# A change to a kernel

A Trainium2 kernel in raw Bass. Each change is traced through the code before it is run; then its result is given, and at the end why.

## The inputs

The reference program's inputs, by name, type and shape:

~~~text
x: float32 [128, 128, 256]
ctx_1024: float32 [128, 128, 256]
mask_1x1xSxS2_ik1: int32 [1, 1, 128, 128]
L0_attn_Wq: float32 [256, 256]
L0_attn_bq: float32 [256]
L0_attn_Wk: float32 [256, 256]
L0_attn_bk: float32 [256]
L0_attn_Wv: float32 [256, 256]
L0_attn_bv: float32 [256]
L0_attn_Wo: float32 [256, 256]
L0_attn_bo: float32 [256]
L0_xattn_wq_w: float32 [256, 256]
L0_xattn_wq_b: float32 [256]
L0_xattn_wk_w: float32 [256, 256]
L0_xattn_wk_b: float32 [256]
L0_xattn_wv_w: float32 [256, 256]
L0_xattn_wv_b: float32 [256]
L0_xattn_wo_w: float32 [256, 256]
L0_xattn_wo_b: float32 [256]
L0_ffn_W_fc: float32 [1024, 256]
L0_ffn_ln_w: float32 [1024]
L0_ffn_ln_b: float32 [1024]
L0_ffn_W_proj: float32 [256, 1024]
~~~

## The kernel

This version passes the check below. Parts that the changes do not touch are left out, as marked.

~~~python
from contextlib import ExitStack
import concourse.bass as bass
from concourse import mybir
F32, F16, BF16, I32 = mybir.dt.float32, mybir.dt.float16, mybir.dt.bfloat16, mybir.dt.int32
ALU = mybir.AluOpType
ACT = mybir.ActivationFunctionType
AX = mybir.AxisListType
P = 128
B, S, D = 128, 128, 256
H = 16
HD = D // H
F = 1024
G = 4
NG = B // G
T = G * S
KT = D // P
FT = F // P
PAIRS = H // 2
HALF = 64
# ... lines 20 to 25 left out
SHIFT = WS * WS
EXP_SCALE = 1.0 / (HD ** 0.5 * SHIFT)
LN_EPS = 1e-5
GAMMA_EPS = 1e-6
# ... lines 30 to 33 left out
SQ, SK, SV, SO, XQ, XK, XV, XO = range(8)
STACK_DMAS = 3 * FT // 2 + 1
# ... lines 36 to 41 stand in the diff
        self.x, self.ctx, self.mask = x, ctx, mask
        self.weights = [sWq, sWk, sWv, sWo, xWq, xWk, xWv, xWo]
        self.qk_biases = [sbq, sbk, xbq, xbk]
        self.v_biases, self.o_biases = [sbv, xbv], [sbo, xbo]
        self.Wfc, self.lnw, self.lnb, self.Wp = Wfc, lnw, lnb, Wp
# ... lines 47 to 54 stand in the diff
        self.s2B = sb("s2B", [P, D])
        self.c2B = sb("c2B", [P, D])
        self.ident = sb("ident", [P, P])
        self.ident16 = sb("ident16", [P, P], F16)
# ... lines 59 to 62 left out
        self.mshift = sb("mshift", [P, 1])
        self.eps = sb("eps", [P, G])
# ... lines 65 to 70 stand in the diff
    sb = lambda name, shape, dt=F32: stack.enter_context(nc.sbuf_tensor(name, shape, dt))
    ps = lambda name, shape, dt=F32: stack.enter_context(nc.psum_tensor(name, shape, dt))
    sem = lambda name: program.enter_context(nc.semaphore(name))
    return sb, ps, sem
def wait(engine, sem, count):
    if not isinstance(count, int) or count > 0:
        engine.wait_ge(sem, count)
# ... lines 78 to 89 stand in the diff
            att.load_first(sp)
            prep.load_weights(sp)
            att.slots(lambda s: att.sync(sp, s), -3, -1)
# ... lines 93 to 98 stand in the diff
            mlp.sync(sp, -1)
            att.slots(lambda s: att.sync(sp, s), LAST, LAST + 2)
            mlp.unrolled(sp, lambda i: mlp.sync(sp, i))
            mlp.await_stores(sp)
# ... lines 103 to 146 left out
        def _(pe):
# ... lines 148 to 151 left out
            prep.turn_ternary(pe, att.even.qk_lo)
            prep.table_products(pe)
            prep.await_tables(pe)
            att.slots(att.tensor, 0, LAST + 2)
# ... lines 156 to 163 stand in the diff
        sb, ps, sem = allocators(nc, stack, program)
        held = sb("held_for_attention", [P, PREPARED])
        fnat = sb("fnat", [P, 2, F * KT])
        neg = sb("neg", [P, F * KT])
        lnb_col = sb("lnb_col", [P, FT])
# ... lines 169 to 172 left out
        thr = sb("thr", [P, 2])
        nthr = sb("nthr", [P, 2])
# ... lines 175 to 179 left out
        wnat = sb("wnat", [P, 8, KT, D])
        wout = sb("wout", [P, 2, KT, D])
# ... lines 182 to 199 stand in the diff
        def load_weights(sp):
            for n, w in enumerate(ORDER):
# ... lines 202 to 208 stand in the diff
                act.dma_start(bcol[:, n], b.rearrange("(m p) -> p m", p=P), allow_slow_non_contiguous=True).then_inc(bias_in, 16)
            for n, b in enumerate(ins.v_biases):
# ... lines 211 to 217 stand in the diff
                nc.gpsimd.memset(t[:, :], 0.0).then_inc(zeroed, 1)
            nc.gpsimd.memset(mhalf[:, :], -0.5).then_inc(zeroed, 1)
# ... lines 220 to 228 left out
            for r in range(2):
                if r:
                    pool.wait_ge(consts, 3)
                nc.gpsimd.affine_select(out=sh.sel[:, :, :], in_=sh.sel[:, :, :], compare_op=ALU.not_equal, fill=SHIFT,
                                        base=-(HALF * r + STEP - 1), pattern=[[-2 * STEP, FT // 2], [-STEP * FT, KT]],
                                        channel_multiplier=1).then_inc(consts, 1)
        def turn_weights(pe):
            pe.wait_ge(consts, 2)
# ... lines 237 to 243 stand in the diff
                elif n == 7:
                    pe.wait_ge(bv_split, 2)
# ... lines 246 to 257 left out
            last.then_inc(bo_mm, 1)
        def weights_high(act):
            for n, w in enumerate(ORDER):
                act.wait_ge(w_T, n + 1)
                nc.scalar.activation(WT[:, w, HI], bank[:, TURN[n], :].rearrange("p (k o) -> p k o", k=KT),
                                     ACT.Copy, scale=WS).then_inc(w_hi, 1)
            act.wait_ge(w_lo, 1)
        def mask_parts(dve):
            dve.wait_ge(mask_in, 16)
# ... lines 267 to 270 left out
            nc.vector.tensor_reduce(cntW[:, :], maskc[:, :], AX.X, ALU.add).then_inc(cnt_done, 1)
            dve.wait_ge(consts, 2)
            for n in range(2):
                half = slice(HALF * n, HALF * (n + 1))
                nc.vector.tensor_copy(maskc2[:, n], maskc[:, half].unsqueeze(1).broadcast_to([P, 2, HALF]))
                nc.vector.tensor_copy(ident2[:, n], ident[:, half].unsqueeze(1).broadcast_to([P, 2, HALF])).then_inc(dup_done, 1)
# ... lines 277 to 279 left out
            return t.rearrange("p (c j s d) -> p c j s d", s=2, j=4, d=HD)[:, :, :, side]
        def weights_low(dve):
# ... lines 282 to 288 stand in the diff
                    for o in range(2):
                        dve.wait_ge(w_in[6 + o], 16)
# ... lines 291 to 293 left out
                        last.then_inc(order_done, 1)
                if n == 6:
                    dve.wait_ge(bv_turned, 1)
                    for c in range(2 * KT):
                        last = nc.vector.tensor_copy(bvB[:, HI, c], bank[:, TURN[7], c:c + 1].broadcast_to([P, P]))
                    last.then_inc(bv_split, 1)
                    dve.wait_ge(bv_split, 1)
                    for c in range(2 * KT):
                        last = nc.vector.tensor_tensor(bvB[:, LO, c], bank[:, TURN[7], c:c + 1].broadcast_to([P, P]), bvB[:, HI, c], ALU.subtract)
                    last.then_inc(bv_split, 1)
                dve.wait_ge(w_hi, n + 1)
                nc.vector.scalar_tensor_tensor(WT[:, w, LO].rearrange("p k o -> p (k o)"), bank[:, TURN[n], :], WS,
                                               WT[:, w, HI].rearrange("p k o -> p (k o)"),
                                               ALU.mult, ALU.subtract).then_inc(w_lo, 1)
            dve.wait_ge(bo_mm, 1)
            nc.vector.scalar_tensor_tensor(boB[:, :, :].rearrange("p n d -> p (n d)"), bank[:, 0, :], 1.0 / WS,
                                           boB[:, :, :].rearrange("p n d -> p (n d)"), ALU.mult, ALU.add).then_inc(bo_done, 1)
        def mask_tables(dve):
# ... lines 312 to 316 left out
            nc.vector.tensor_scalar(mfloor[:, :], cntW[:, :], 0.0, NEG, ALU.is_le, ALU.mult).then_inc(cnt_done, 1)
            for jq in range(4):
                for block in range(BLOCKS):
                    nc.vector.tensor_scalar(cntL[VW * jq:VW * (jq + 1), block:block + 1], cntW[VW * block:VW * (block + 1), :], WS, None,
                                            ALU.mult).then_inc(cnt_done, 1)
            dve.wait_ge(cnt_done, 2)
# ... lines 323 to 328 stand in the diff
                    last = nc.vector.tensor_scalar(to[:, h], bank[:, 4, at:at + S], NEG, None, ALU.mult)
# ... lines 330 to 341 stand in the diff
                dve.wait_ge(neg_done, n + 1)
                nc.vector.scalar_tensor_tensor(fnat[:, n], fnat[:, n], thr[:, n:n + 1], neg[:, :],
                                               ALU.is_gt, ALU.subtract).then_inc(tern_done, 1)
        def ternary_out(dve):
            for kt in range(KT):
                dve.wait_ge(fc_T, kt + 1)
                nc.vector.tensor_copy(wfcT[:, kt].rearrange("p (a h) -> p a h", a=2), bank[:, 2 * kt:2 * kt + 2, :]).then_inc(fc_out, 1)
# ... lines 349 to 357 left out
        def total(pe):
            pe.wait_ge(abs_done, 2)
            pe.wait_ge(bo_done, 1)
            nc.tensor.matmul(bank[:, 0, 0:2], ones[:, :], asum[:, :], start=True, stop=True).then_inc(total_done, 1)
        def turn_ternary(pe, tiles_out):
            fc = fnat[:, 0].rearrange("p (t d) -> p t d", t=FT)
            pj = fnat[:, 1].rearrange("p (t h) -> p t h", t=KT)
            pe.wait_ge(tern_done, 2)
            for kt in range(KT):
                for t in range(FT):
                    last = nc.tensor.transpose(bank[:, 2 * kt + t // 4, (t % 4) * P:(t % 4 + 1) * P],
                                               fc[:, t, kt * P:(kt + 1) * P], ident[:, :])
                last.then_inc(fc_T, 1)
            for half in range(2):
                if half:
                    pe.wait_ge(fc_out, 1)
                else:
                    pe.wait_ge(tiles_out, 4)
                for t in range(4 * half, 4 * half + 4):
                    for m in range(KT):
                        o = (t % 2) * D + m * P
# ... lines 379 to 385 stand in the diff
        def projection_out(act):
            for to in (wpT32, wpT):
                for half in range(2):
                    act.wait_ge(pj_T, half + 1)
# ... lines 390 to 397 stand in the diff
            last.then_inc(lnb_done, 1)
        def tables_out(dve):
            dve.wait_ge(c2_mm, 1)
            for n, to in enumerate((c2B, s2B)):
# ... lines 402 to 404 left out
        def table_products(pe):
            pe.wait_ge(lnb_done, 1)
            pe.wait_ge(fc_out, 2)
            for t in range(FT):
                if t % 4 == 0:
                    pe.wait_ge(pj_out, t // 4 + 1)
                last = nc.tensor.matmul(bank[:, 2, 0:D], lnB[:, t], wpT32[:, t], start=(t == 0), stop=(t == FT - 1))
            last.then_inc(c2_mm, 1)
        def await_tables(pe):
            pe.wait_ge(m_out, 1)
# ... lines 415 to 421 stand in the diff
        prep.table_products, prep.tables, prep.tables_out, prep.await_tables = table_products, tables, tables_out, await_tables
        prep.consts, prep.w_lo, prep.bo_done = consts, w_lo, bo_done
        return prep
class Job:
    def __init__(self, cross, g, n):
        self.cross, self.g, self.n, self.k = cross, g, n, n // 2
        self.wq, self.wk, self.wv, self.wo = range(4 if cross else 0, 8 if cross else 4)
        self.which = 1 if cross else 0
class Chain:
    def __init__(self, name, sb, sem):
# ... lines 432 to 470 left out
        self.exp_done = sem(n + "_exp_done")
        self.pv_done = sem(n + "_pv_done")
# ... lines 473 to 482 left out
def attention(nc, program, ins, sh, x1_dram, x2_dram, prep):
# ... lines 484 to 491 left out
    jobs = [Job(cross, g, n) for n, (cross, g) in enumerate(kinds)]
    crosses = [job for job in jobs if job.cross]
    with ExitStack() as stack:
        sb, ps, sem = allocators(nc, stack, program)
        even_stk = sb("even_stk", [P, 2, 2, FT // 2, KT, T], F16)
        even = Chain("even", sb, sem)
        odd = Chain("odd", sb, sem)
        xn = sb("xn", [P, G, D])
        xs = sb("xs", [P, 2, G, D], F16)
        qk = sb("qk", [P, 4, KT, T], F16)
        odd_stk = sb("odd_stk", [P, 2, 2, FT // 2, KT, T], F16)
        even.stk, odd.stk = even_stk, odd_stk
# ... lines 504 to 516 stand in the diff
        pbank = ps("product_bank", [P, 2, 512])
        primed = sem("primed")
        c_loaded, cs_hi, cs_lo = sem("c_loaded"), sem("cs_hi"), sem("cs_lo")
# ... lines 520 to 525 stand in the diff
            return stored if job.cross else x1_stored
        class Slot:
# ... lines 528 to 537 left out
        def stack_rows(sp, ch, job, block):
# ... lines 539 to 541 left out
            for j in range(FT // 2):
                rows = slice(2 * HD * j, 2 * HD * (j + 1))
                sp.dma_start(ch.stk[block::STEP, ring, :, j], qk[rows, parts]).then_inc(ch.stacked, 16)
            if block == 0:
                blank = ch.stk[2 * STEP - 1::2 * STEP, ring, 1, 0, 0:1].broadcast_to([H, FT, T])
                for first in (STEP - 1, 2 * STEP - 1)[:2 if job.k < 2 else 1]:
                    sp.dma_start(ch.stk[first::2 * STEP, ring, 0].rearrange("p j k t -> p (j k) t"), blank).then_inc(ch.stacked, 16)
        def sp_slot(sp, s):
# ... lines 550 to 586 left out
            def maxima():
                if s.max:
                    sp.wait_ge(a.mT_out, s.max.k + 1)
                    sp.dma_start(a.stk[STEP - 1::2 * STEP, s.max.k % 2, 0].rearrange("p j k t -> p (j k) t"),
                                 a.negmT[:, :].unsqueeze(1).broadcast_to([H, FT, T])).then_inc(a.m_in, 16)
# ... lines 592 to 600 left out
        def pool_slot(pool, s, bias_done=None):
# ... lines 602 to 614 left out
            def residual():
                if s.out:
                    pool.wait_ge(a.op_out, s.out.k + 1)
                    nc.gpsimd.tensor_tensor(xn[:, :, :], xn[:, :, :], a.xb[:, s.out.k % 2], ALU.add).then_inc(a.y_ready, 1)
            def biased():
                if s.norm:
                    if s.out:
                        pool.wait_ge(a.y_ready, s.out.k + 1)
                    if bias_done is not None:
                        pool.wait_ge(bias_done, 1)
                    if s.max:
# ... lines 626 to 631 stand in the diff
                    nc.gpsimd.tensor_tensor(b.ve[:, :], b.mv[:, :, 1], sh.eps[:, :], ALU.add).then_inc(b.var_ready, 1)
                    nc.gpsimd.tensor_tensor(b.nmean[:, :], b.mv[:, :, 0], sh.mone[:, :].broadcast_to([P, G]), ALU.mult).then_inc(b.nmean_ready, 1)
                    pool.wait_ge(b.var_ready, s.mom.k + 1)
                    wait(pool, b.xn_ready, s.mom.k)
                    nc.gpsimd.tensor_tensor(b.rstd[:, :], b.ve[:, :], sh.mhalf[:, :], ALU.pow).then_inc(b.rstd_ready, 1)
                    pool.wait_ge(b.nmean_ready, s.mom.k + 1)
                    pool.wait_ge(b.rstd_ready, s.mom.k + 1)
# ... lines 639 to 644 stand in the diff
            low_outputs(b, s.exp, 0)
            deviations()
        def act_slot(s):
# ... lines 648 to 652 left out
            def tile(n):
                if s.proj:
# ... lines 655 to 657 left out
                    act.activation(qk[:, 1 + n // 2, n % 2], pbank[:, n % 2], ACT.Identity,
                                   bias=sh.bcol[:, 2 * s.proj.which + n // 2, n % 2:n % 2 + 1]).then_inc(b.qk_hi, 1)
            def exps(p):
# ... lines 661 to 670 stand in the diff
                    act.activation(ahl[:, HI, kt], attT[:, kt], ACT.Copy).then_inc(ch.a_hi, 1)
            def normalise(*batches):
# ... lines 673 to 688 left out
            def split_context():
                if s.norm and s.norm.cross:
# ... lines 691 to 693 left out
                    act.activation(xs[:, HI], cin[:, :, :], ACT.Copy).then_inc(cs_hi, 1)
            def products_out():
                if s.out:
# ... lines 697 to 701 left out
                    act.activation(xn[:, :, :].rearrange("p b d -> p (b d)"), pbank[:, :, :].rearrange("p a d -> p (a d)"),
                                   ACT.Copy, scale=1.0 / WS).then_inc(a.op_out, 1)
# ... lines 704 to 740 left out
        def dve_slot(s):
            dve = nc.vector
            a, b = s.a, s.b
            def maximum(m):
                if s.max:
                    dve.wait_ge(a.s_mm, 8 * s.max.k + m + 1)
                    g, eight = divmod(m, 2)
                    dve.tensor_reduce(a.mx[:, g * H:(g + 1) * H].rearrange("p (r e j) -> p r e j", r=2, e=2)[:, :, eight],
                                      sbank[:, :, :].rearrange("p r (j k) -> p r j k", j=4), AX.X, ALU.max).then_inc(a.max_done, 1)
# ... lines 750 to 767 left out
            def outputs(ch, job, qd):
                if job is None:
                    return
                k = job.k
                if qd:
                    dve.wait_ge(ch.ao_ready, 4 * k + qd)
                elif s.out:
                    dve.wait_ge(a.ao_ready, 4 * s.out.k + 4)
                dve.wait_ge(ch.pv_done, 4 * k + qd + 1)
                dve.transpose(obank[:, 1], obank[:, 0]).then_inc(ch.o_turned, 1)
                dve.wait_ge(ch.o_turned, 4 * k + qd + 1)
                o = obank[:, 1].rearrange("p (b t c) -> p b t c", b=G, t=BLOCKS)[:, :, :, 0:HD + 1]
                if job.cross:
                    if qd == 0:
                        dve.wait_ge(ue_ready, 2 * job.g + 2)
                        dve.wait_ge(ecnt_ready, job.g + 1)
                    dve.tensor_tensor(o, o, ue[:, :, :, qd, :].rearrange("p t b c -> p b t c"), ALU.add).then_inc(ch.den_ready, 1)
                    dve.wait_ge(ch.den_ready, 4 * den_jobs(job) + qd + 1)
                num, den = o[:, :, :, 0:HD], o[:, :, :, HD]
                recs = rec[:, qd].rearrange("p (b t) -> p b t", b=G)
                dve.reciprocal(recs, den).then_inc(ch.rec_ready, 1)
                dve.wait_ge(ch.rec_ready, 4 * k + qd + 1)
                kt, side = divmod(qd, 2)
                to = att[:, kt].rearrange("p (b t c) -> p b t c", b=G, t=BLOCKS)[:, :, :, HD * side:HD * (side + 1)]
                dve.tensor_tensor(to, num, recs.unsqueeze(3).broadcast_to([P, G, BLOCKS, HD]), ALU.mult).then_inc(ch.ao_ready, 1)
# ... lines 793 to 796 left out
            def negate():
                if s.max:
                    dve.wait_ge(a.max_done, 8 * s.max.k + 8)
                    if s.max.cross:
                        dve.scalar_tensor_tensor(a.negm[:, :], a.mx[:, :], sh.mfloor[:, :], sh.mshift[:, :].broadcast_to([P, G * H]), ALU.max, ALU.mult).then_inc(a.negm_ready, 1)
                    else:
                        dve.tensor_tensor(a.negm[:, :], a.mx[:, :], sh.mshift[:, :].broadcast_to([P, G * H]), ALU.mult).then_inc(a.negm_ready, 1)
            def masked_arguments():
                if s.max and s.max.cross:
                    dve.wait_ge(m_turned, s.max.g + 1)
                    dve.tensor_scalar(ew[:, :, :, :].rearrange("p t b q -> p (t b q)"), sbank[:, 1, 0:BLOCKS * G * QUADS], 0.0, MASKED * HD ** 0.5, ALU.min, ALU.add).then_inc(earg_ready, 1)
            def moments():
                if s.mom:
# ... lines 810 to 814 left out
                    wait(dve, b.var_ready, s.mom.k)
                    wait(dve, b.nmean_ready, s.mom.k)
# ... lines 817 to 827 left out
            maximum(0)
            tile(1)
            maximum(1)
            maximum(2)
# ... lines 832 to 839 stand in the diff
            maximum(6)
            outputs(b, s.exp, 2)
            maximum(7)
# ... lines 843 to 847 left out
        def pe_slot(s):
            pe = nc.tensor
            a, b = s.a, s.b
            def add_mask(bank, mask):
                for h in range(2):
                    for r in range(2):
                        rows = slice(HALF * r, HALF * (r + 1))
                        pe.matmul(bank[:, r].rearrange("p (b s) -> p b s", b=G), sh.pick[rows, h], mask[rows, h].unsqueeze(1).broadcast_to([HALF, G, S]), start=(h == 0), stop=False, skip_group_check=True)
            def scores(m):
# ... lines 857 to 859 left out
                if m == 0:
                    pe.wait_ge(a.stacked, stacked_by(s.max.k + 1))
                    if s.exp:
                        pe.wait_ge(b.mT_out, s.exp.k + 1)
                        if s.exp.cross:
                            pe.wait_ge(earg_ready, s.exp.g + 1)
# ... lines 866 to 869 left out
                for j in range(4):
                    for r in range(2):
                        rows = slice(HALF * r, HALF * (r + 1))
# ... lines 873 to 875 left out
            def shifted(p):
                if s.exp is None:
                    return
                if p == 0:
                    pe.wait_ge(b.m_in, 16 * (s.exp.k + 1))
                if p:
# ... lines 882 to 899 stand in the diff
                    pe.wait_ge(a.o_turned, 4 * s.out.k + 4)
                for g in range(G):
# ... lines 902 to 908 stand in the diff
                    return
                k = s.proj.k
                if n == 0:
                    pe.wait_ge(b.x_turned, 16 * (k + 1))
                    if s.proj.n == 0:
                        pe.wait_ge(prep.w_lo, 8)
                if n < 2:
                    if s.exp:
                        pe.wait_ge(b.v_ready, 2 * s.exp.k + n + 1)
# ... lines 918 to 973 left out
            def masked_values():
# ... lines 975 to 977 left out
                for block in range(BLOCKS):
                    for jq in range(4):
                        heads = a.vals[:, 0:G * H * VC].rearrange("p (b k s j c) -> p j (b k) s c", b=G, k=KT, s=2, c=VC)[:, jq, :, :, 0:HD]
                        at = block % 2 * D
                        last = pe.matmul(ebank[VW * jq:VW * (jq + 1), block // 2, at:at + D], sh.maskcT[:, VW * block:VW * (block + 1)],
# ... lines 983 to 988 stand in the diff
            tile(2)
            shifted(0)
            scores(1)
            tile(3)
# ... lines 993 to 1008 stand in the diff
            values(0, 1)
# ... lines 1010 to 1017 left out
        def load_context(sp):
            sp.dma_start(cin[:, :, :], ctx_groups[0]).then_inc(c_loaded, 16)
        def await_primed(sp, count):
            sp.wait_ge(primed, count)
        def prime_queries(dve, ch, ring, consts):
            dve.wait_ge(consts, 4)
            dve.tensor_copy(ch.stk[:, ring, 1], sh.sel[:, :, :].unsqueeze(3).broadcast_to([P, FT // 2, KT, T])).then_inc(primed, 1)
# ... lines 1025 to 1027 left out
        part = Program()
        part.slots, part.load_first, part.load_context, part.await_primed = slots, load_first, load_context, await_primed
        part.prime_queries, part.prime_values, part.even, part.odd = prime_queries, prime_values, even, odd
# ... lines 1031 to 1037 stand in the diff
    STEPS = 2 * G
    TURN_BANK = (0, 1, 2, 0, 1, 2, 0, 1)
    with ExitStack() as stack:
        sb, ps, sem = allocators(nc, stack, program)
# ... lines 1042 to 1055 left out
        hrstd = sb("hrstd", [P, 2, G])
        hnmr = sb("hnmr", [P, G])
# ... lines 1058 to 1068 stand in the diff
        xhi_ready, xlo_ready, x_turned = sem("ffn_xhi_ready"), sem("ffn_xlo_ready"), sem("ffn_x_turned")
        h_mm, hid_ready, hstats_done, hmv_ready = sem("h_mm"), sem("hid_ready"), sem("hstats_done"), sem("hmv_ready")
# ... lines 1071 to 1082 left out
        def sp_body(sp, i):
            for half in range(2):
                k = 2 * i + half
                n = k + 1
                if here(n):
                    sp.wait_ge(xlo_ready, n + 1)
                    wait(sp, h_mm, 8 * (n - 1))
# ... lines 1090 to 1163 left out
        def dve_body(i):
# ... lines 1165 to 1172 left out
            for half in range(2):
                k = 2 * i + half
                n, q, f = k + 1, k - 1, k - 2
                for s in range(STEPS):
# ... lines 1177 to 1185 left out
                    if s == 1 and here(f):
                        dve.wait_ge(y_mm, 8 * (f + 1))
                        dve.wait_ge(base_ready, f + 1)
                        for b in range(G):
                            dve.scalar_tensor_tensor(y[:, half, b], ybk[:, b], hrstd[:, half, b:b + 1], y[:, half, b],
                                                     ALU.mult, ALU.add).then_inc(y_ready, 1)
# ... lines 1192 to 1195 left out
                    if s == 1 and here(n):
                        dve.wait_ge(rstd_ready, n + 1)
                        dve.scalar_tensor_tensor(nmr[:, :], mv[:, :, 0], -1.0, rstd[:, :], ALU.mult, ALU.mult).then_inc(nmr_ready, 1)
                    if s == 2 and here(q):
                        dve.wait_ge(hrstd_ready, q + 1)
                        wait(dve, shift_ready, q)
                        dve.scalar_tensor_tensor(hnmr[:, :], hmv[:, 1 - half, :, 0], -1.0, hrstd[:, 1 - half], ALU.mult, ALU.mult).then_inc(hnmr_ready, 1)
                    if here(q):
                        dve.wait_ge(ghi_ready, 8 * q + s + 1)
                        dve.scalar_tensor_tensor(ghl[:, LO, s], tbk[:, TURN_BANK[s]], sh.lnwc[:, s:s + 1], ghl[:, HI, s],
                                                 ALU.mult, ALU.subtract).then_inc(glo_ready, 1)
                    if s > 3 and here(n + 1):
                        if s == 4:
                            dve.wait_ge(loaded[half], 16 * ((n + 1) // 2 + 1) if isinstance(n, int) else 16 * (i + 2))
                        dve.bn_stats(stats[:, s - 4], src[:, half, s - 4]).then_inc(stats_done, 1)
        def pe_body(i):
            pe = nc.tensor
            def second(q, t):
                pe.wait_ge(glo_ready, 8 * q + t + 1)
                for b in range(G):
# ... lines 1216 to 1222 stand in the diff
            for half in range(2):
                k = 2 * i + half
                n, q, f = k + 1, k - 1, k - 2
                for s in range(STEPS):
                    if here(q):
                        if s == 0:
                            pe.wait_ge(hid_ready, 8 * (q + 1))
                        wait(pe, glo_ready, 8 * q + s - (2 if s > 2 else (5 if s == 2 else 1)))
                        for b in range(G):
                            last = pe.transpose(tbk[:, TURN_BANK[s], b * S:(b + 1) * S], hid[:, 1 - half, b, s * P:(s + 1) * P], sh.ident[:, :])
                        last.then_inc(gT_ready, 1)
                    if s == 0 and here(f):
                        second(f, FT - 1)
# ... lines 1236 to 1246 stand in the diff
                        for t in ((), (), (0,), (1,), (2,), (3,), (4,), (5, 6))[s]:
                            second(q, t)
        def load_first(sp):
# ... lines 1250 to 1255 stand in the diff
            for i in range(1, NG // 2 + 1):
                body(i)
# ... lines 1258 to 1260 left out
        part = Program()
        part.steps, part.unrolled, part.load_first, part.await_stores = steps, unrolled, load_first, await_stores
        part.sync, part.gpsimd, part.scalar, part.vector, part.tensor = sp_body, pool_body, act_body, dve_body, pe_body
# ... lines 1264 to 1282 left out
~~~

## The check

Each version is built for the chip and then run in the instruction-level simulator with its race detector on. The run must end, and the outputs must be finite and agree with the reference within bounds. A version can fail by a data race, a semaphore race, a deadlock, NaN or inf, wrong values, a read of memory that it has not written, or a refusal by the build. The simulator fills memory that was never written with NaN and refuses most reads of bytes that still belong to an earlier tile.

## Change 1, to the kernel above

~~~diff
--- before.py
+++ after.py
@@ -36,6 +36,7 @@
 PREPARED = 29600
 LEAD = 6
 CTX_RINGS = 3
+KEPT = (0, 1, 2, 3)
 class Inputs:
     def __init__(self, x, ctx, mask, sWq, sbq, sWk, sbk, sWv, sbv, sWo, sbo,
                  xWq, xbq, xWk, xbk, xWv, xbv, xWo, xbo, Wfc, lnw, lnb, Wp):
@@ -47,8 +48,6 @@
 class Shared:
     def __init__(self, sb):
         self.WT = sb("WT", [P, 8, 2, KT, D], F16)
-        self.wfcT = sb("wfcT", [P, KT, F], F16)
-        self.wpT = sb("wpT", [P, FT, D], F16)
         self.bcol = sb("bcol", [P, 4, KT])
         self.boB = sb("boB", [P, 2, D])
         self.lnwc = sb("lnwc", [P, FT])
@@ -65,6 +64,7 @@
         self.maskB = sb("maskB", [P, 2, S], BF16)
         self.maskBT = sb("maskBT", [P, 2, S], BF16)
         self.maskcT = sb("maskcT", [P, S])
+        self.keepT = sb("keepT", [P, S], I32)
         self.cntL = sb("cntL", [P, BLOCKS])
         self.mfloor = sb("mfloor", [P, 1])
 def allocators(nc, stack, program):
@@ -78,12 +78,14 @@
 def decoder_layer_kernel(nc, ins, out):
     x1_dram = nc.dram_tensor("x1_scratch", (B, S, D), F32, kind="Internal").ap()
     x2_dram = nc.dram_tensor("x2_scratch", (B, S, D), F32, kind="Internal").ap()
+    wfc_dram = nc.dram_tensor("wfc_scratch", (P, KT * F), F16, kind="Internal").ap()
+    wp_dram = nc.dram_tensor("wp_scratch", (P, FT * D), F16, kind="Internal").ap()
     with ExitStack() as stack, nc.Block() as block:
         sb, _, _ = allocators(nc, stack, stack)
         sh = Shared(sb)
-        prep = setup(nc, stack, ins, sh)
+        prep = setup(nc, stack, ins, sh, wfc_dram, wp_dram)
         att = attention(nc, stack, ins, sh, x1_dram, x2_dram, prep)
-        mlp = ffn(nc, stack, sh, x2_dram, out, att)
+        mlp = ffn(nc, stack, sh, x2_dram, out, att, wfc_dram, wp_dram)
         LAST = 2 * NG
         @block.sync
         def _(sp):
@@ -93,6 +95,7 @@
             att.await_primed(sp, 1)
             att.slots(lambda s: att.sync(sp, s), -1, 0)
             att.await_primed(sp, 8)
+            prep.store_made(sp)
             att.load_context(sp)
             att.slots(lambda s: att.sync(sp, s), 0, LAST)
             mlp.load_first(sp)
@@ -156,8 +159,8 @@
             mlp.steps(pe, mlp.tensor)
 class Program:
     pass
-def setup(nc, program, ins, sh):
-    WT, wfcT, wpT, bcol, boB, c2B, s2B = sh.WT, sh.wfcT, sh.wpT, sh.bcol, sh.boB, sh.c2B, sh.s2B
+def setup(nc, program, ins, sh, wfc_dram, wp_dram):
+    WT, bcol, boB, c2B, s2B = sh.WT, sh.bcol, sh.boB, sh.c2B, sh.s2B
     ident, ident16, pick, mhalf = sh.ident, sh.ident16, sh.pick, sh.mhalf
     maskB, maskBT, maskcT, cntL, mfloor = sh.maskB, sh.maskBT, sh.maskcT, sh.cntL, sh.mfloor
     with ExitStack() as stack:
@@ -182,18 +185,20 @@
         wpT32 = wnat[:, 0:4].rearrange("p w k d -> p (w k) d")
         lnB = wnat[:, 4:6].rearrange("p w k (a c) -> p (w k a) c", c=P)
         identO = sb("identO", [P, P])
+        wfcT = sb("wfcT_made", [P, KT, F], F16)
+        wpT = sb("wpT_made", [P, FT, D], F16)
         bank = ps("setup_bank", [P, 8, 512])
         w_in = [sem("w_in%d" % n) for n in range(8)]
-        f_in, bias_in, lnb_in, lnw_in, mask_in = sem("f_in"), sem("bias_in"), sem("lnb_in"), sem("lnw_in"), sem("mask_in")
+        f_in, bias_in, mask_in = sem("f_in"), sem("bias_in"), sem("mask_in")
         zeroed, consts = sem("zeroed"), sem("consts")
         w_T, w_hi, w_lo = sem("w_T"), sem("w_hi"), sem("w_lo")
-        abs_done, total_done, gamma_done, thr_done = sem("abs_done"), sem("total_done"), sem("gamma_done"), sem("thr_done")
+        abs_done, total_done, thr_done = sem("abs_done"), sem("total_done"), sem("thr_done")
         neg_done, tern_done = sem("neg_done"), sem("tern_done")
         fc_T, fc_out, pj_T, pj_out = sem("fc_T"), sem("fc_out"), sem("pj_T"), sem("pj_out")
         lnb_done, c2_mm, c2_done = sem("lnb_done"), sem("c2_mm"), sem("c2_done")
         dup_done, m_mm, m_out = sem("dup_done"), sem("m_mm"), sem("m_out")
         m_done, cnt_done = sem("m_done"), sem("cnt_done")
-        bv_turned, order_done, bv_split, bo_mm, bo_done = sem("bv_turned"), sem("order_done"), sem("bv_split"), sem("bo_mm"), sem("bo_done")
+        made_stored, bv_turned, order_done, bv_split, bo_mm, bo_done = sem("made_stored"), sem("bv_turned"), sem("order_done"), sem("bv_split"), sem("bo_mm"), sem("bo_done")
         ORDER = (SQ, SK, SV, XQ, XK, XV, SO, XO)
         TURN = (6, 7, 0, 1, 2, 3, 4, 5)
         PROJECTION = (6, 0)
@@ -202,7 +207,13 @@
                 sp.dma_start(wnat[:, w], ins.weights[w].rearrange("(m p) i -> p m i", p=P)).then_inc(w_in[n], 16)
             sp.dma_start(fnat[:, 0], ins.Wfc.rearrange("(t p) d -> p t d", p=P)).then_inc(f_in, 16)
             sp.dma_start(fnat[:, 1], ins.Wp.rearrange("(t p) h -> p t h", p=P)).then_inc(f_in, 16)
-            sp.dma_start(lnb_col[:, :], ins.lnb.rearrange("(t p) -> p t", p=P), allow_slow_non_contiguous=True).then_inc(lnb_in, 16)
+            sp.dma_start(lnb_col[:, :], ins.lnb.rearrange("(t p) -> p t", p=P), allow_slow_non_contiguous=True).then_inc(f_in, 16)
+        def store_made(sp):
+            sp.wait_ge(fc_out, 2)
+            sp.dma_start(wfc_dram, wfcT[:, :, :].rearrange("p k f -> p (k f)")).then_inc(made_stored, 16)
+            sp.wait_ge(pj_out, 4)
+            sp.dma_start(wp_dram, wpT[:, :, :].rearrange("p t d -> p (t d)")).then_inc(made_stored, 16)
+            sp.wait_ge(made_stored, 32)
         def load_small(act):
             act.dma_start(imask[:, :], ins.mask[0, 0]).then_inc(mask_in, 16)
             for n, b in enumerate(ins.qk_biases):
@@ -211,7 +222,7 @@
                 act.dma_start(bv_col[:, n * KT:(n + 1) * KT], b.rearrange("(m p) -> p m", p=P), allow_slow_non_contiguous=True).then_inc(bias_in, 16)
             for n in range(2):
                 act.dma_start(boB[:, n], ins.o_biases[n].partition_broadcast(P)).then_inc(bias_in, 16)
-            act.dma_start(sh.lnwc[:, :], ins.lnw.rearrange("(t p) -> p t", p=P), allow_slow_non_contiguous=True).then_inc(lnw_in, 16)
+            act.dma_start(sh.lnwc[:, :], ins.lnw.rearrange("(t p) -> p t", p=P), allow_slow_non_contiguous=True).then_inc(bias_in, 16)
         def constants(pool):
             nc.gpsimd.memset(sh.sel[:, :, :], 0.0).then_inc(zeroed, 1)
             for t in (ident, ident16):
@@ -237,7 +248,7 @@
             for n, w in enumerate(ORDER):
                 if n == 4:
                     pe.wait_ge(order_done, 1)
-                    pe.wait_ge(bias_in, 16 * 8)
+                    pe.wait_ge(bias_in, 16 * 9)
                     nc.tensor.matmul(bank[:, TURN[7], 0:2 * KT], identO[:, :], bv_col[:, :], start=True, stop=True).then_inc(bv_turned, 1)
                 elif n == 6:
                     pe.wait_ge(order_done, 3)
@@ -282,7 +293,7 @@
             for side in range(2):
                 last = nc.vector.tensor_copy(by_quads(identO[:, :], side), by_heads(ident[:, :], side))
             last.then_inc(order_done, 1)
-            dve.wait_ge(bias_in, 16 * 8)
+            dve.wait_ge(bias_in, 16 * 9)
             nc.vector.tensor_scalar(bcol[:, :, :], bcol[:, :, :], WS, None, ALU.mult)
             for n, w in enumerate(ORDER):
                 if n == 4:
@@ -323,6 +334,7 @@
             nc.vector.tensor_scalar(mfloor[:, :], mfloor[:, :], MASKED * HD ** 0.5 * SHIFT, None, ALU.add).then_inc(cnt_done, 1)
             dve.wait_ge(m_mm, 1)
             nc.vector.tensor_copy(maskcT[:, :], bank[:, 5, 0:S])
+            nc.vector.tensor_scalar(sh.keepT[:, :], bank[:, 5, 0:S], -1.0, None, ALU.add)
             for n, to in enumerate((maskB, maskBT)):
                 for h in range(2):
                     at = (2 * n + h) * S
@@ -330,12 +342,12 @@
             last.then_inc(m_out, 1)
         def ternary(dve):
             dve.wait_ge(total_done, 1)
-            nc.vector.tensor_scalar(thr[:, :], bank[:, 0, 0:2], 1.0 / (F * D), GAMMA_EPS, ALU.mult, ALU.add).then_inc(gamma_done, 1)
-            dve.wait_ge(gamma_done, 1)
+            nc.vector.tensor_scalar(thr[:, :], bank[:, 0, 0:2], 1.0 / (F * D), GAMMA_EPS, ALU.mult, ALU.add).then_inc(thr_done, 1)
+            dve.wait_ge(thr_done, 1)
             nc.vector.tensor_scalar(nthr[:, :], thr[:, :], -0.5, None, ALU.mult).then_inc(thr_done, 1)
-            dve.wait_ge(thr_done, 1)
+            dve.wait_ge(thr_done, 2)
             nc.vector.tensor_scalar(thr[:, :], thr[:, :], 0.5, None, ALU.mult).then_inc(thr_done, 1)
-            dve.wait_ge(thr_done, 2)
+            dve.wait_ge(thr_done, 3)
             for n in range(2):
                 wait(dve, tern_done, n)
                 nc.vector.tensor_scalar(neg[:, :], fnat[:, n], nthr[:, n:n + 1], None, ALU.is_lt).then_inc(neg_done, 1)
@@ -379,7 +391,7 @@
                         last = nc.tensor.transpose(bank[:, PROJECTION[half] + t // 2 % 2, o:o + P], pj[:, m, t * P:(t + 1) * P], ident[:, :])
                 last.then_inc(pj_T, 1)
         def magnitudes(act):
-            act.wait_ge(f_in, 32)
+            act.wait_ge(f_in, 48)
             for n in range(2):
                 wait(act, abs_done, n)
                 nc.scalar.activation(neg[:, :], fnat[:, n], ACT.Abs, accum_out=asum[:, n:n + 1]).then_inc(abs_done, 1)
@@ -390,8 +402,8 @@
                     nc.scalar.activation(to[:, 4 * half:4 * half + 4, :].rearrange("p (a t) d -> p a (t d)", a=2),
                                          bank[:, PROJECTION[half]:PROJECTION[half] + 2, :], ACT.Copy).then_inc(pj_out, 1)
         def tables(dve):
-            dve.wait_ge(lnb_in, 16)
-            dve.wait_ge(lnw_in, 16)
+            dve.wait_ge(f_in, 48)
+            dve.wait_ge(bias_in, 16 * 9)
             for t in range(FT):
                 nc.vector.tensor_copy(lnB[:, t, 0:HALF], lnb_col[:, t:t + 1].broadcast_to([P, HALF]))
                 last = nc.vector.tensor_copy(lnB[:, t, HALF:P], sh.lnwc[:, t:t + 1].broadcast_to([P, HALF]))
@@ -415,7 +427,7 @@
             pe.wait_ge(pj_out, 4)
             pe.wait_ge(c2_done, 1)
         prep = Program()
-        prep.load_weights, prep.load_small, prep.constants = load_weights, load_small, constants
+        prep.load_weights, prep.load_small, prep.constants, prep.store_made = load_weights, load_small, constants, store_made
         prep.turn_weights, prep.weights_high, prep.weights_low, prep.mask_parts = turn_weights, weights_high, weights_low, mask_parts
         prep.mask_products, prep.turn_ternary, prep.ternary, prep.ternary_out = mask_products, turn_ternary, ternary, ternary_out
         prep.magnitudes, prep.projection_out, prep.mask_tables, prep.total = magnitudes, projection_out, mask_tables, total
@@ -504,13 +516,13 @@
         att = sb("att", [P, KT, T])
         attT = sb("attT", [P, KT, T])
         ahl = sb("ahl", [P, 2, KT, T], F16)
-        prob = sb("prob", [P, 3, 2, T])
-        cin = sb("ctx_in", [P, G, D])
-        chl = sb("ctx_hl", [P, CTX_RINGS, 2, G, KT, S], F16)
+        prob = sb("prob", [P, 4, 2, T])
         rec = sb("rec", [P, QUADS, G * BLOCKS])
         ew = sb("ew", [P, BLOCKS, G, QUADS])
         ue = sb("ue", [P, BLOCKS, G, QUADS, HD + 1])
         held = sb("held_wait", [P, 1])
+        cin = sb("ctx_in", [P, G, D])
+        chl = sb("ctx_hl", [P, CTX_RINGS, 2, G, KT, S], F16)
         sbank = ps("score_bank", [P, 2, 512])
         ebank = ps("exp_bank", [P, 2, 512])
         obank = ps("out_bank", [P, 2, 512])
@@ -520,6 +532,7 @@
         c_turned = sem("c_turned")
         m_turned, earg_ready, ew_ready, ecnt_ready = sem("m_turned"), sem("earg_ready"), sem("ew_ready"), sem("ecnt_ready")
         u_mm, ue_ready, x1_stored, stored = sem("u_mm"), sem("ue_ready"), sem("x1_stored"), sem("stored")
+        kept = sem("kept")
         def chain(job):
             return odd if job.n % 2 else even
         def stored_by(job):
@@ -626,6 +639,11 @@
                         pool.wait_ge(a.negm_ready, s.max.k + 1)
                     bias = sh.boB[:, s.norm.which:s.norm.which + 1, :].broadcast_to([P, G, D])
                     nc.gpsimd.tensor_tensor(a.xb[:, s.norm.k % 2], a.src[:, :, :], bias, ALU.add).then_inc(a.xb_ready, 1)
+            def keep_unmasked(p):
+                if s.exp and s.exp.cross and p in KEPT:
+                    pool.wait_ge(b.exp_done, 8 * s.exp.k + p + 1)
+                    tile = prob[:, p % 4].rearrange("p r (b s) -> p (r b) s", s=S).bitcast(I32)
+                    nc.gpsimd.tensor_tensor(tile, tile, sh.keepT[:, :].unsqueeze(1).broadcast_to([P, 2 * G, S]), ALU.bitwise_and).then_inc(kept, 1)
             def deviations():
                 if s.mom:
                     pool.wait_ge(b.moments, s.mom.k + 1)
@@ -639,6 +657,8 @@
                     nc.gpsimd.tensor_tensor(b.nmr[:, :], b.nmean[:, :], b.rstd[:, :], ALU.mult).then_inc(b.nmr_ready, 1)
             low_context()
             low_outputs(a, s.out, 1)
+            for p in KEPT:
+                keep_unmasked(p)
             low_norm()
             residual()
             biased()
@@ -661,10 +681,10 @@
                 if s.exp:
                     if p == 0 and s.out:
                         act.wait_ge(a.pv_done, 4 * s.out.k + 4)
-                    if p > 2 and p % 2:
-                        act.wait_ge(b.pv_done, 4 * s.exp.k + (p - 3) // 2 + 1)
+                    if p > 3 and p % 2 == 0:
+                        act.wait_ge(b.pv_done, 4 * s.exp.k + (p - 4) // 2 + 1)
                     act.wait_ge(b.st_mm, 8 * s.exp.k + p + 1)
-                    act.activation(prob[:, p % 3], ebank[:, :, :], ACT.Exp, scale=EXP_SCALE).then_inc(b.exp_done, 1)
+                    act.activation(prob[:, p % 4], ebank[:, :, :], ACT.Exp, scale=EXP_SCALE).then_inc(b.exp_done, 1)
             def split_outputs(ch, job, kt):
                 if job:
                     act.wait_ge(ch.aT_ready, 2 * job.k + kt + 1)
@@ -832,8 +852,12 @@
             tile(2)
             tile(3)
             maximum(3)
-            outputs(b, s.exp, 0)
-            maximum(4)
+            if s.exp and s.exp.cross:
+                maximum(4)
+                outputs(b, s.exp, 0)
+            else:
+                outputs(b, s.exp, 0)
+                maximum(4)
             maximum(5)
             outputs(b, s.exp, 1)
             turn_att(b, s.exp, 0)
@@ -882,18 +906,21 @@
                     pe.wait_ge(b.exp_done, 8 * s.exp.k + p)
                 elif s.exp.cross:
                     pe.wait_ge(ue_ready, 2 * s.exp.g + 2)
-                if s.exp.cross:
+                masked = s.exp.cross and p not in KEPT
+                if masked:
                     add_mask(ebank, sh.maskBT)
                 for g in range(G):
                     for r in range(2):
                         rows = slice(HALF * r, HALF * (r + 1))
                         last = pe.matmul(ebank[:, r, g * S:(g + 1) * S], b.stk[rows, s.exp.k % 2, 1, p % 4, p // 4, g * S:(g + 1) * S],
-                                         b.stk[rows, s.exp.k % 2, 0, p % 4, p // 4, g * S:(g + 1) * S], start=not s.exp.cross, stop=True, skip_group_check=True)
+                                         b.stk[rows, s.exp.k % 2, 0, p % 4, p // 4, g * S:(g + 1) * S], start=not masked, stop=True, skip_group_check=True)
                 last.then_inc(b.st_mm, 1)
             def weighted(qd):
                 if s.exp is None:
                     return
                 pe.wait_ge(b.exp_done, 8 * s.exp.k + 2 * qd + 2)
+                if s.exp.cross:
+                    pe.wait_ge(kept, len(KEPT) * s.exp.g + sum(1 for p in KEPT if p < 2 * qd + 2))
                 if qd:
                     pe.wait_ge(b.o_turned, 4 * s.exp.k + qd)
                 elif s.out:
@@ -902,7 +929,7 @@
                     for jq in range(4):
                         at = (g * H + 4 * qd + jq) * VC
                         last = pe.matmul(obank[VW * jq:VW * (jq + 1), 0, g * S:(g + 1) * S], b.vals[:, at:at + VW],
-                                         prob[:, (2 * qd + jq // 2) % 3, jq % 2, g * S:(g + 1) * S], start=True, stop=True, skip_group_check=True)
+                                         prob[:, (2 * qd + jq // 2) % 4, jq % 2, g * S:(g + 1) * S], start=True, stop=True, skip_group_check=True)
                 last.then_inc(b.pv_done, 1)
             def tile(n):
                 if s.proj is None:
@@ -983,6 +1010,7 @@
                                          heads, start=True, stop=True, skip_group_check=True)
                     if block % 2:
                         last.then_inc(u_mm, 1)
+            late = s.exp is not None and s.exp.cross
             tile(0)
             tile(1)
             scores(0)
@@ -993,16 +1021,22 @@
             shifted(1)
             scores(2)
             shifted(2)
-            weighted(0)
+            if not late:
+                weighted(0)
             scores(3)
             shifted(3)
             products(0, 1)
+            if late:
+                weighted(0)
             scores(4)
             shifted(4)
-            weighted(1)
+            if not late:
+                weighted(1)
             scores(5)
             shifted(5)
             products(2, 3)
+            if late:
+                weighted(1)
             shifted(6)
             scores(6)
             weighted(2)
@@ -1031,7 +1065,7 @@
         part.sync, part.gpsimd, part.scalar, part.vector, part.tensor = sp_slot, pool_slot, act_slot, dve_slot, pe_slot
         part.stored = stored
         return part
-def ffn(nc, program, sh, x2_dram, out, before):
+def ffn(nc, program, sh, x2_dram, out, before, wfc_dram, wp_dram):
     x2_groups = x2_dram.rearrange("(n b) s d -> n s b d", b=G)
     out_groups = out.rearrange("(n b) s d -> n s b d", b=G)
     HF = F // 2
@@ -1058,11 +1092,14 @@
         ghl = sb("ghl", [P, 2, FT, T], F16)
         y = sb("ffn_y", [P, 2, G, D])
         held = sb("ffn_held_wait", [P, 2, G + 1])
+        wfcT = sb("wfcT", [P, KT, F], F16)
+        wpT = sb("wpT", [P, FT, D], F16)
         hbk = ps("hbk", [P, 2, HF])
         tbk = ps("tbk", [P, 3, T])
         ybk = ps("ybk", [P, G, D])
         loaded = [sem("ffn_even_loaded"), sem("ffn_odd_loaded")]
         stored = [sem("ffn_even_stored"), sem("ffn_odd_stored")]
+        made_loaded = sem("made_loaded")
         stats_done = sem("ffn_stats_done")
         moments, var_ready, rstd_ready = sem("ffn_moments"), sem("ffn_var_ready"), sem("ffn_rstd_ready")
         nmr_ready, xn_ready, xc_ready = sem("ffn_nmr_ready"), sem("ffn_xn_ready"), sem("ffn_xc_ready")
@@ -1216,7 +1253,7 @@
                     if t == 0 and b % 2 == 0:
                         wait(pe, y_ready, 4 * (q - 1) + b + 2)
                     for part in (HI, LO):
-                        last = pe.matmul(ybk[:, b], ghl[:, part, t, b * S:(b + 1) * S], sh.wpT[:, t],
+                        last = pe.matmul(ybk[:, b], ghl[:, part, t, b * S:(b + 1) * S], wpT[:, t],
                                          start=(t == 0 and part == HI and b % 2 == 0), stop=(t == FT - 1 and part == LO),
                                          skip_group_check=True)
                 last.then_inc(y_mm, 1)
@@ -1236,11 +1273,13 @@
                     if here(k):
                         if s == 0:
                             pe.wait_ge(x_turned, 16 * (k + 1))
+                            if isinstance(k, int) and k == 0:
+                                pe.wait_ge(made_loaded, 32)
                         wait(pe, hid_ready, 8 * k + s - 1)
                         for part in (HI, LO):
                             for kt in range(KT):
                                 last = pe.matmul(hbk[:, s % 2], xhl[:, half, part, s // 2, kt],
-                                                 sh.wfcT[:, kt, s % 2 * HF:(s % 2 + 1) * HF],
+                                                 wfcT[:, kt, s % 2 * HF:(s % 2 + 1) * HF],
                                                  start=(part == HI and kt == 0), stop=(part == LO and kt == KT - 1))
                         last.then_inc(h_mm, 1)
                     if here(q):
@@ -1250,6 +1289,8 @@
             sp.wait_ge(before.stored, 16 * (NG - 2))
             for n in range(2):
                 sp.dma_start(src[:, n], x2_groups[n]).then_inc(loaded[n], 16)
+            sp.dma_start(wfcT[:, :, :].rearrange("p k f -> p (k f)"), wfc_dram).then_inc(made_loaded, 16)
+            sp.dma_start(wpT[:, :, :].rearrange("p t d -> p (t d)"), wp_dram).then_inc(made_loaded, 16)
         def unrolled(sp, body):
             body(0)
             sp.wait_ge(before.stored, 16 * NG)
~~~

### Trace

**Step 1. Hunks in order.**
- `KEPT = (0, 1, 2, 3)` is added.
- `Shared` loses `wfcT` and `wpT` (4096 B each per partition) and gains `keepT` (I32, 512 B).
- Two DRAM scratches appear; SP calls `prep.store_made` after `await_primed(sp, 8)` and before `load_context`.
- Setup allocates `wfcT_made` and `wpT_made` last. `lnb_in`, `lnw_in` and `gamma_done` go; `made_stored` comes.
- `f_in` now totals 48, `bias_in` 16*9, `thr_done` 3.
- DVE writes `keepT` from `bank[:, 5]`.
- `prob` has 4 rings; `cin` and `chl` move behind `held`.
- Pool gets `keep_unmasked`; semaphore `kept` is new.
- The Exp ring wait, DVE order, `shifted` start flags, `weighted` waits and PE order change.
- The FFN allocates `wfcT`, `wpT` at its end, loads them in `load_first`, and PE waits `made_loaded`.

**Step 2. Merged semaphores.** `f_in`: Wfc, Wp and lnb give 48, and both printed waits ask 48. `bias_in`: 4 + 2 + 2 + 1 = 9 DMAs, and the three printed waits ask 16*9. Each is the full total, so no partial arrival meets a wait. `thr_done`: thr gives 1, wait 1; nthr gives 2, wait 2; the halved thr gives 3, wait 3. Three semaphores leave and three come (`made_stored`, `kept`, `made_loaded`), so the count stays level.

**Step 3. Making and storing the FFN weights.** `fc_out` is incremented once per kt, so 2 means all of `wfcT`. In `projection_out`, `for to in (wpT32, wpT)` makes four increments, the last two for `wpT`, so `pj_out` 4 means all of it. SP then waits `made_stored` 32, the full count of two DMAs; the Trainium skill (DMA page) says only the full increment means the data landed. The FFN loads are issued later on the same SP queue, so DRAM is written before it is read.

**Step 4. Can an attention buffer overwrite the made tiles before the store has read them?** They lie behind `held_for_attention`, 29600*4 = 118400 B, then fnat 16384, neg 8192, wnat 16384, wout 4096 and small tiles, so above 163456 B. Chain sizes are left out, so the exact attention tile there is not determinable. By writer: `cin` is loaded by SP after `store_made`. Everything from an exp job on (`prob`, `rec`, `att`, `ue`) needs `pe.wait_ge(b.m_in, ...)`, whose DMA SP issues in slot 0 or later, again after `sp.wait_ge(made_stored, 32)`. `chl` needs `cin` first. The early-written tiles (stacks, qk, xs) come earlier in the allocation and keep their offsets relative to setup, as both regions start behind `Shared`.

**Step 5. Does the new SP wait stop itself?** SP needs `fc_out` and `pj_out`. PE produces their inputs in `turn_ternary`, which waits `tern_done` and `even.qk_lo` 4. The latter belongs to the first projection, whose SP work is in slots before 0, already issued. No printed setup wait needs `cin`. The ACT and DVE main lists are left out.

**Step 6. keepT.** The bank holds the transpose of `maskc`. `cntW` counts ones, and `mfloor` falls to NEG where the count is 0, so 1 marks a masked key. Adding -1 gives 0 for masked and -1, all ones, for kept, exact in I32. Is the axis right? `maskcT` contracts with `vals` over keys, so partition is key; `ebank` has stationary part 1 (keys) and moving part 0 (queries carrying the max), so partition is key there also. `keepT` precedes `last.then_inc(m_out, 1)` on DVE; PE's `await_tables` waits `m_out`, then st_mm, exp_done and Pool follow. Closed.

**Step 7. The Pool operand.** `prob[:, p % 4]` is [P, 2, 512], viewed [P, 8, 128], and the broadcast `keepT` matches. Both inputs and the output are I32 in SBUF, no PSUM. Each core works its own 16 partitions. Is `bitwise_and` on 32-bit integers accepted on GpSimd? The Trainium skill (GPSIMD page) names exact 32-bit integer add there and does not say for bitwise operations. This stays an open build risk. If accepted, the AND also clears a masked exponential of any size.

**Step 8. prob ring of 4.** Exp p=4 writes ring 0 and waits pv_done 4k+1, the reader of p 0 and 1; p=5 writes ring 1, covered by it. p=6 waits 4k+2, the reader of 2 and 3; p=7 is covered. p=0 waits the previous job's four. `weighted` reads `(2*qd + jq//2) % 4`, so qd 2 reads rings 0, 1 and qd 3 reads 2, 3: matching.

**Step 9. kept.** Per cross group there are four increments on Pool. For g=0, qd 0 waits 2, qd 1 waits 4, qd 2 and 3 wait 4; for g=31, 126 and 128. Only Pool increments it, in p order. Pool's write is ordered after Exp by `exp_done` and before the next Exp by PE's pv_done.

**Step 10. Does Pool's wait close a cycle?** Keep p=3 needs shifted(3), which needs exp_done of p=2; Exp 0 to 3 wait for no pv_done of this job. `products(0, 1)` needs `low_outputs(a, s.out, 1)`, which stands before the keeps. Residual and later Pool work already followed `op_out`, hence `products(2, 3)`, which PE issues after shifted(5). `low_norm` stands behind the keeps too; its output feeds a later projection as far as printed.

**Step 11. PE against DVE.** Late order: shifted(3), products(0,1), weighted(0), scores(4), shifted(4), scores(5), shifted(5), products(2,3), weighted(1). DVE: maximum(3), maximum(4), outputs 0, maximum(5), outputs 1. maximum(4) needs scores(4), behind weighted(0), which needs only Pool. scores(5) needs a maximum already before outputs 0. Exp 4 needs weighted(0), issued before. weighted(1) needs outputs 0. Exp 6 needs weighted(1), before shifted(6). No cycle.

**Step 12. PSUM in `shifted`.** Unmasked p use start=True for each disjoint 128 columns, single matmuls; row tile r writes bank r, so the two row tiles do not share a bank. For p of 4 and above the mask matmul still starts the group.

**Step 13. FFN loads.** They are issued after slot LAST-1, while exp of the last odd job and the last outputs still run. Where `wfcT` and `wpT` fall over attention tiles depends on left-out FFN and Chain lines. Stack ring 0, qk, xs, cin and chl are dead then; xn and odd ring 1 are not. Undecided. PE waits `made_loaded` 32 at k = 0 before the first use, which also orders `second`.

**Step 14. Space.** `Shared` falls by 8192 - 512; attention adds 4096; FFN adds 8192. Attention shrinks in total, and FFN grows by 512.

**Step 15. Weighing.** No printed line shows a fault. The riskiest new accesses are the FFN weight load over attention memory, unresolved by print, and Pool's AND in `prob`, whose ordering closes at `pe.wait_ge(kept, ...)`. A build refusal of the bitwise operation on Pool ranks first among possible faults, then a race at the FFN load. The forecast is a pass with moderate confidence.

Verdict before the run: it passes the check (chance of passing: 62 in 100).

### Result

The version was refused by the build.

~~~text
AssertionError: tensor_tensor on nc.gpsimd: bitwise_and on dt.int32 tiles has no Pool-engine integer datapath (neuron-cc: NCC_EBIR039 "Integer operation bitwise_and with dtype int32 not supported on Pool engine"); the 32-bit integer ops there are add, subtract, mult, divide and pow; the bit-vector ops and bypass run on nc.vector.tensor_tensor, mod and abs_max on neither engine's tensor_tensor
  line 548, in slots: program(Slot(n))
  line 111, in <lambda>: att.slots(lambda s: att.gpsimd(pool, s), -1, LAST)
  line 661, in pool_slot: keep_unmasked(p)
  line 646, in keep_unmasked: nc.gpsimd.tensor_tensor(tile, tile, sh.keepT[:, :].unsqueeze(1).broadcast_to([P, 2 * G, S]), ALU.bitwise_and).then_inc(kept, 1)
~~~

## Trying a fix

Step 7 left open whether Pool accepts this operation, and step 15 ranked the refusal first: line 646's `bitwise_and` on `dt.int32` tiles is what the message rejects. Pool's listed `mult` needs `keepT` of 1 or 0 and preserves both the bits and the engine order.

~~~diff
--- before.py
+++ after.py
@@ -335,5 +335,5 @@
             dve.wait_ge(m_mm, 1)
             nc.vector.tensor_copy(maskcT[:, :], bank[:, 5, 0:S])
-            nc.vector.tensor_scalar(sh.keepT[:, :], bank[:, 5, 0:S], -1.0, None, ALU.add)
+            nc.vector.tensor_scalar(sh.keepT[:, :], bank[:, 5, 0:S], -1.0, 1.0, ALU.mult, ALU.add)
             for n, to in enumerate((maskB, maskBT)):
                 for h in range(2):
@@ -644,5 +644,5 @@
                     pool.wait_ge(b.exp_done, 8 * s.exp.k + p + 1)
                     tile = prob[:, p % 4].rearrange("p r (b s) -> p (r b) s", s=S).bitcast(I32)
-                    nc.gpsimd.tensor_tensor(tile, tile, sh.keepT[:, :].unsqueeze(1).broadcast_to([P, 2 * G, S]), ALU.bitwise_and).then_inc(kept, 1)
+                    nc.gpsimd.tensor_tensor(tile, tile, sh.keepT[:, :].unsqueeze(1).broadcast_to([P, 2 * G, S]), ALU.mult).then_inc(kept, 1)
             def deviations():
                 if s.mom:
~~~

The message lists `mult` among Pool's 32-bit integer operations. `keepT` becomes 1 for a kept key and 0 for a masked one, so the product keeps the exponential's bits or clears them, even for inf. No count, wait or allocation changes. The remaining risks are a multiply that rounds large integers and the FFN load of step 13 over attention memory, which the refused build could have hidden. A pass is more likely than not. Chance of passing: 77 in 100.

The patched version failed with a data race.

~~~text
RaceCondition: Single-core race (core 0)
WRITE(wout) without proper synchronization with prior op WRITE(held_wait) which is DVE instruction #22, but this WRITE is only synchronized with DVE instructions through #21.
Prior Instruction I-7909 : DVE Memset wait:S[odd_stats_done]>=4 out=[dt.float32@held_wait_set:[[1, 128], [1, 1]]] mode=Const constant=0 
Current Instruction I-7931 : DVE TensorCopy out=[dt.float32@wout_set+528:[[1024, 128], [32, 16], [1, 16]]] in=[dt.float32@wnat_set+3648:[[4096, 128], [128, 4], [1, 64]]]  update:S[order_done]++1
~~~

### A second try, on top of the first

The first fault is gone: the build accepts `mult`. A race that the refusal hid now shows. The change moved `cin` and `chl` behind `held`, so `held_wait` came down onto setup's `wout`. DVE's memset of it, instruction #22, precedes the `wout` copy at +528 in `weights_low`, whose waits cover DVE only through #21. Step 4 listed no such early writer.

A repair must put `held` off setup's tiles. The copy starts at byte 2112, so at most 1984 B of `wout` follow `held`'s start, then `identO` 512 and the made tiles 8192: 10688 B. `cin` and `chl` take 4096 + 12288 = 16384 B. Declared after them, `held` clears setup; a DVE wait would only order the overlap.

~~~diff
--- before.py
+++ after.py
@@ -521,7 +521,7 @@
         ew = sb("ew", [P, BLOCKS, G, QUADS])
         ue = sb("ue", [P, BLOCKS, G, QUADS, HD + 1])
-        held = sb("held_wait", [P, 1])
         cin = sb("ctx_in", [P, G, D])
         chl = sb("ctx_hl", [P, CTX_RINGS, 2, G, KT, S], F16)
+        held = sb("held_wait", [P, 1])
         sbank = ps("score_bank", [P, 2, 512])
         ebank = ps("exp_bank", [P, 2, 512])
~~~

`held` becomes attention's last tile again, past the end of `wpT_made`, and the space total stays the same. `cin` and `chl` only move down a little; `cin` is still loaded after `made_stored` reaches 32, and `chl` is written from it. The remaining risk is an FFN tile over attention memory, above all the `wfcT` and `wpT` loads, since their offsets rest on left-out lines. A pass is more likely than not. Chance of passing: 72 in 100.

The patched version passed the check.

The run confirms that both faults are gone and the outputs agree; the patched version was not run on a chip. The patch cures: Pool's multiply still masks all four `KEPT` tiles, and `held` leaves setup's memory instead of gaining a wait. It gives up the placement of `cin` and `chl` behind `held`, and `bitwise_and` with the all-ones `keepT`. A DVE wait that orders the memset before the copy would also have answered this race, so "must" in the second try is too strong. Agreement within bounds does not show that the multiply keeps every bit of a kept exponential, as the first try says it does.

## Why change 1 failed

For Pool the deciding rule is the build's own: an operation must exist for that engine and dtype together. Before the change `add_mask(ebank, sh.maskBT)` did this masking on PE, so the rule did not come into play.

For the race, the rule is the detector's: a DVE write to bytes that another tile used needs a proven order after the earlier write, even where both writes are DVE's, as here. Earlier, `cin` and `chl` stood in front of `held` and kept it clear of setup.

On a chip. The build refuses this version, so no program exists and nothing reaches a chip.

The trace in hindsight. Step 7 left the deciding point open. It quoted the right operation, asked "Is `bitwise_and` on 32-bit integers accepted on GpSimd?", cited only the integer add, and left it "an open build risk". Step 15 ranked that risk first and still forecast a pass. Every other printed Pool `tensor_tensor` is an `add`, a `mult` or a `pow`, so none of them vouched for the operation. Step 15's "No printed line shows a fault" is false: the refused line is printed in `keep_unmasked`.

Step 4 missed the second fault: it asked only about the made tiles, while the race is on `wout`. Step 1 had noted that `cin` and `chl` move behind `held`, but step 4 sorted attention's tiles by writer without `held`. Its offset behind `Shared` fell by 16384 - 4096 = 12288 B: the two tiles no longer precede it, and `prob` grew. The stacks, `qk` and `xs` precede `prob`, so what step 4 says of their offsets stands. The memset itself likely stands in a left-out line.

Step 13's undecided FFN load was the other named risk. The patched version leaves that load as it was and passes, so the check finds no fault there.

Step 11's "which needs only Pool" is too narrow: `weighted(0)` also waits `b.exp_done` and, with `s.out`, `a.o_turned` from DVE. The passing run shows that no deadlock came of it.

To carry over. When a change moves an operation to another engine or dtype, look for positive support for that operation, dtype and engine together; support for integer add on Pool does not cover a bitwise operation there, and a point left open should lower the forecast. When tiles are reordered, check every tile whose offset moves, the smallest included, against each tile that can share its bytes, and check how their accesses are ordered.
